# A change to a kernel

A Trainium2 kernel in raw Bass. Each change is traced through the code before it is run; then its result is given, and at the end why.

## The inputs

From the reference program:

~~~python
kernel_name = 'mk_gps_d1_gnn_r8_4f17bc'
~~~

The reference program's inputs, by name, type and shape:

~~~text
x: float32 [1250, 1024]
src: int32 [21250]
dst: int32 [21250]
L0_gnn_W: float32 [1024, 1024]
L0_gnn_b: float32 [1024]
L0_mix_Wq: float32 [1024, 1024]
L0_mix_bq: float32 [1024]
L0_mix_Wk: float32 [1024, 1024]
L0_mix_bk: float32 [1024]
L0_mix_Wv: float32 [1024, 1024]
L0_mix_bv: float32 [1024]
L0_mix_Wo: float32 [1024, 1024]
L0_mix_bo: float32 [1024]
L0_ffn_norm1_w: float32 [1024]
L0_ffn_norm2_w: float32 [1024]
L0_ffn_qkv_w: float32 [3072, 1024]
L0_ffn_qkv_b: float32 [3072]
L0_ffn_out_w: float32 [1024, 1024]
L0_ffn_out_b: float32 [1024]
L0_ffn_gate_w: float32 [8, 1024]
L0_ffn_w1: float32 [8, 256, 1024]
L0_ffn_b1: float32 [8, 256]
L0_ffn_w2: float32 [8, 256, 1024]
L0_ffn_b2: float32 [8, 256]
L0_ffn_w3: float32 [8, 1024, 256]
L0_ffn_b3: float32 [8, 1024]
~~~

## The kernel

This version passes the check below. Parts that the changes do not touch are left out, as marked.

~~~python
import numpy as np
import concourse.bass as bass
from concourse import mybir
from contextlib import ExitStack
F32 = mybir.dt.float32
F32R = mybir.dt.float32r
F16 = mybir.dt.float16
I32 = mybir.dt.int32
ALU = mybir.AluOpType
ACT = mybir.ActivationFunctionType
AX = mybir.AxisListType
N = 1250
D = 1024
TT, TP = 10, 125
KT = D // 128
# ... lines 16 to 19 left out
CH_N = [(0, 512), (512, 512), (1024, 226)]
CH_D = [(0, 512), (512, 512)]
# ... lines 22 to 26 left out
def build(nc, io):
    ctx = ExitStack()
    with ctx:
# ... lines 30 to 53 left out
        for signal, like in (("hi", "lo"), ("e", "m"), ("st1", "st0"), ("slab1", "slab0"), ("sh", "split"), ("rr1", "rr0"), ("rr2", "rr0"), ("rr3", "rr0"),
                             ("rh", "res"), ("in1", "in0"), ("tv", "tr"), ("nb", "tr"), ("rt", "tr"), ("nh", "tr"), ("ms", "sq"),
                             ("rsd", "sq"), ("rmsr", "sq"), ("ag", "var"), ("sd", "var"), ("rc", "var")):
            per_phase[signal] = per_phase[like]
        def before(name):
            ph, _, signal = name.partition("_")
# ... lines 60 to 65 left out
        def sem(name):
            name = before(name)[0]
            if name not in sems:
                sems[name] = ctx.enter_context(nc.semaphore(name))
            return sems[name]
        base = nc.sbuf_base + (-nc.sbuf_base) % 32
        A0 = base
# ... lines 73 to 75 left out
        W0 = RAW0 + 8192
        C0 = W0 + 16384
        cpos = [C0]
        def at(name, shape, dt, off):
            return nc.alloc_sbuf_tensor_at(name, shape, dt, offset=off, align_bytes=16)
        def const(name, cols, dt=F32):
# ... lines 82 to 88 left out
        def scratch(name, rows, cols, dt=F32):
# ... lines 90 to 92 left out
        PS = ctx.enter_context(nc.psum_tensor("products", [128, 2, 1536], F32))
        PX = ctx.enter_context(nc.psum_tensor("small_products", [128, 2, 512], F32))
        T1 = at("work1", [128, 1024], F32, W0)
        T2 = at("work2", [128, 1024], F32, W0 + 4096)
        HI = at("stage_hi", [128, 1024], F32R, W0 + 8192)
        LO = at("stage_lo", [128, 1024], F32R, W0 + 12288)
# ... lines 99 to 104 left out
        b1 = const("b1_col", 16)
        b2 = const("b2_col", 16)
        n1w = const("norm1_col", KT)
        n2w = const("norm2_col", KT)
        stat6 = const("stat6", 12)
        mv = const("mean_var", 2)
        rstd = const("rstd", 1)
        mean_all = const("x1_mean", TT)
        rstd_all = const("x1_rstd", TT)
        dis = const("deg_inv_sqrt", TT)
        zr = const("z_recip", 2)
        small = const("small", 8)
# ... lines 117 to 121 left out
        wk = weights("wk", KT * D, B0)
        wg = weights("wg", KT * D, A0)
        kres = pair("k_resident", TT * D, B0)
        m1T = pair("m1T", KT * D, A0)
        wo = weights("wo", KT * D, B0)
        m3 = pair("m3", KT * D, A0 + 0)
# ... lines 128 to 130 left out
        rT = pair("rT", KT * N, A0)
        wv2 = weights("wv2", KT * D, B0)
        wo2 = weights("wo2", KT * D, A0)
        zT = pair("zT", KT * N, B0)
# ... lines 135 to 147 left out
        ACC = scratch("acc_rows", N, D, F32)
        X1 = scratch("x1_rows", N, D, F32)
        RT = scratch_pair("r_cols", D, N)
# ... lines 151 to 153 left out
        XY = scratch("xy_rows", N, D, F32)
# ... lines 155 to 157 left out
        V, S, P, SP, TE = nc.vector, nc.scalar, nc.gpsimd, nc.sync, nc.tensor
        def wait(eng, name, value):
            if isinstance(value, int) and value <= 0:
                return
            eng.wait_ge(sem(name), before(name)[1] + value)
        def apart(eng):
            eng.sem_inc(sem("apart"), 1)
# ... lines 165 to 173 left out
        def product(out, lhs, rhs, kts, kp, m, chunks, rw, lw=None, last=True, come=None):
            lw = lw or m
# ... lines 176 to 182 stand in the diff
                            end = kt == kts - 1 and l is lhs[1] and last
                            ins = TE.matmul(out[0:m, off:off + n], l[0:kp, kt * lw:kt * lw + m],
                                            r[0:kp, kt * rw + off:kt * rw + off + n], start=first, stop=end)
                        first = False
            return ins
        ends = {}
# ... lines 189 to 195 left out
        ends["q"] = stage_ends("q", 8, 3)
        ends["k"] = stage_ends("k", 10, 2)
        ends["h"] = stage_ends("h", 10, 2)
        ends["m1"] = [("m1_mm", 8), ("m1_lo", 16)]
        ends["m2"] = stage_ends("m2", 8, 2)
        ends["m3"] = [("m3_mm", 8), ("m3_lo", 16), ("ks_col", 1)]
# ... lines 202 to 208 stand in the diff
        ends["op"] = [("op_mm", 10), ("op_rt", 10), ("op_st", 160)]
        ends["gate"] = [("gate_ct", TT), ("gate_st", 16)]
        ends["ex"] = [("ex_mm", 32), ("ex_lo", 48), ("ex_st0", 32 * 24), ("ex_st1", 32 * 24)]
        def copy_words(eng, out, in_):
            ap = [v.bitcast(F32) if v.dtype == F32R else v for v in (out, in_)]
            return eng.dma_start(ap[0], ap[1])
        def ln_store(sp, t):
            wait(sp, "ln_lo", t + 1)
            for part, buf in ((0, HI), (1, LO)):
                copy_words(sp, XN[part][t * TP:(t + 1) * TP, :], buf[0:TP, :]).then_inc(sem("ln_st"), 16)
# ... lines 219 to 223 left out
        def fetch_raw(eng, ph, src, dst, pieces):
            per = pieces // 4
# ... lines 226 to 229 left out
        def store_tile_pair(sp, dst, t, name):
            for part, buf in ((0, HI), (1, LO)):
                copy_words(sp, dst[part].rearrange("(k p) c -> p k c", p=128)[:, :, t * TP:(t + 1) * TP],
                             buf[:, 0:KT * TP].rearrange("p (k c) -> p k c", k=KT)).then_inc(sem(name), 16)
        def row_stream(sp, ph, load, rows_in, rows_out, first=None):
# ... lines 235 to 257 left out
                wait(sp, ph + "_v", 2 * (TT - 1) + (c + 1))
                sums(TT - 1, c)
# ... lines 260 to 271 stand in the diff
        edge_row = at("edge_row", [128, EC], I32, SA)
        edge_pair = at("edge_pair", [128, EC, 2], F32, SA + 704)
# ... lines 274 to 317 left out
        lg = at("logits", [128, 8], F32, A0 + 50112)
        m8 = at("top8", [128, 8], F32, A0 + 50144)
        top_i = at("top_index", [128, 8], mybir.dt.uint32, A0 + 50176)
        top_f = at("top_index_f", [128, 8], F32, A0 + 50208)
        eight = at("expert_number", [128, 8], F32, A0 + 54608)
        mask = at("mask", [128, 8], F32, A0 + 50240)
# ... lines 324 to 329 stand in the diff
        assert A0 + 131072 + 33024 + 4096 <= RAW0
        NT = 2 * TT
        GROUPS = {"c": (8, 10), "b": (4, 8), "a": (0, 4)}
# ... lines 333 to 336 left out
        def group_read(g, b):
            k0, k1 = GROUPS[g]
            v = PS[0:TP, b, 1250:1500] if g == "c" else PX[0:TP, "ab".index(g), 0:4 * TP]
            return v.rearrange("p (k c) -> p k c", k=k1 - k0)
        def pT_part(pb, part, g, j):
            k0, k1 = GROUPS[g]
# ... lines 343 to 345 left out
        def _(sp):
            def load_slab_raw(ph, src, s, b):
                copy_words(sp, RAW[:, b, :], src[s].rearrange("p k m -> p (k m)")).then_inc(sem(f"{ph}_raw{b}"), 16)
# ... lines 349 to 353 left out
            def stream(ph, n, load, store, chunks, used="_mm", ahead=None, late=None):
                per = len(chunks)
                def store_slab(s, b):
                    for c in range(per):
                        q = per * b + c
                        wait(sp, ph + "_lo", s * per + c + 1)
# ... lines 360 to 447 left out
            def mix_first():
                copy_words(sp, bias_a[0:TP, :], io["bo"].partition_broadcast(TP)).then_inc(sem("o_bias"), 16)
                wait(sp, "scattered", 16 * EC)
                copy_words(sp, sorted_e[:, :, :].rearrange("p c e -> p (c e)"),
                           SORTED.rearrange("(p c) e -> p (c e)", p=128)).then_inc(sem("sorted_in"), 16)
                for t in (0, 1):
# ... lines 454 to 478 stand in the diff
                   lambda: fetch_raw(sp, "v", io["Wv2"], wv2, 8))
            copy_words(sp, bias_a[0:TP, :], io["bv2"].partition_broadcast(TP)).then_inc(sem("v2_bias"), 16)
            def store_v(s, c, h):
                for part, buf in ((0, HI), (1, LO)):
                    dst = VR.rearrange("t (h e d) -> t h e d", h=HEADS, e=2)[bass.ds(s * TP, TP), 8 * c:8 * c + 8, part, :]
# ... lines 484 to 487 left out
            def load_head(h, b):
                for part in (0, 1):
                    half = slice(64 * part, 64 * part + 64)
                    copy_words(sp, q_st[b][half, :], QK[part][bass.ds(h * HD, HD), :]).then_inc(sem(f"head{b}"), 16)
                    for dup in (0, 1):
                        copy_words(sp, k_st[b][part][64 * dup:64 * dup + 64, :],
                                     QK[part][bass.ds(h * HD + D, HD), :]).then_inc(sem(f"head{b}"), 16)
# ... lines 495 to 513 left out
                    store_out(HEADS - 2 + b, b, g)
            enter(sp, "att")
# ... lines 516 to 532 stand in the diff
            load_slab_raw("ex", io["W12"], 0, 0)
            wait(sp, "gate_ct", TT)
            copy_words(sp, CTS, combT[0:EXPERTS, :]).then_inc(sem("gate_st"), 16)
# ... lines 536 to 575 left out
        def _(pool):
# ... lines 577 to 592 left out
                                ALU.subtract).then_inc(sem("k_res"), 1)
# ... lines 594 to 626 left out
            P.tensor_tensor(L[0][1][:, 0:1024], RAW[:, 0, :], L[0][0][:, 0:1024].bitcast(F32),
                            ALU.subtract).then_inc(sem("gate_split"), 1)
            enter(pool, "gate")
            for r in rounds(pool, EXPERTS):
                for j in range(2):
                    for b in (0, 1):
                        wait(pool, f"ex_raw{b}", 32 * r + 16 * j + 16)
                        wait(pool, "ex_mm", 4 * r + 2 * j + b - 1)
# ... lines 635 to 637 left out
                        P.tensor_tensor(L[b][1][:, 0:1024], RAW[:, b, :], L[b][0][:, 0:1024].bitcast(F32),
                                        ALU.subtract).then_inc(sem("ex_split"), 1)
# ... lines 640 to 642 left out
        def _(pe):
            def slabs(ph, n, slab_unit, kts, kp, m, rhs, rw, chunks, per_ev, ev, split, prev=None, come=None):
                for r in rounds(pe, n // 2):
                    for b in (0, 1):
                        if split:
                            wait(pe, ph + "_split", 2 * r + b + 1)
                        else:
                            wait(pe, f"{ph}_slab{b}", slab_unit * r + slab_unit)
                        wait(pe, ph + ev, per_ev * (2 * r + b - 1))
                        start = isinstance(r, int)
                        if prev and start:
                            wait(pe, prev[0], prev[1] - (1 - b) * prev[2])
# ... lines 655 to 660 stand in the diff
                wait(pe, ph + "_tv", t)
                for f in range(KT):
                    ins = TE.transpose(PX[:, f // 4, (f % 4) * TP:(f % 4) * TP + TP],
                                       src[0:TP, f * 128:f * 128 + 128], ident[0:TP, 0:TP])
                ins.then_inc(sem(ph + "_tr"), 1)
# ... lines 666 to 668 left out
            slabs("q", 8, 0, KT, 128, 128, xnT, N, CH_N, 3, "_psf", True)
            wait(pe, "edges", 48)
            wait(pe, "sort_tile_n", 1)
# ... lines 672 to 679 stand in the diff
            for off, n in CH_D:
                for kt in range(TT):
                    for part in (0, 1):
                        ins = TE.matmul(PS[:, 0, off:off + n], ones_r[0:TP, :], kres[part][0:TP, kt * D + off:kt * D + off + n],
                                        start=kt == 0 and part == 0, stop=kt == TT - 1 and part == 1)
# ... lines 685 to 696 stand in the diff
                for b in (0, 1):
                    wait(pe, f"mix_slab{b}", 32 * r + 32)
                    wait(pe, "mix_v", 2 * (2 * r + b - 1))
                    for kt in range(KT):
# ... lines 701 to 703 left out
                    product(PS[:, b, :], L[b], m3, KT, 128, TP, CH_D, D).then_inc(sem("mix_mm"), 1)
# ... lines 705 to 716 left out
            for i in range(TT):
                for j in range(TT):
                    ins = TE.matmul(PX[0:TP, 0, 2 * i:2 * i + 2], counts[0:TP, j, i * TP:i * TP + TP],
                                    ones2[0:TP, :], start=j == 0, stop=j == TT - 1)
# ... lines 721 to 738 stand in the diff
                if j % TT == 0:
                    wait(pe, f"head{hb}", 112 * r + 112 * (j // NT + 1))
# ... lines 741 to 747 left out
            def transpose_probs(r, j, g):
                n, b = r * NT + j, j % 2
                k0, k1 = GROUPS[g]
# ... lines 751 to 784 left out
            transpose_probs(end, NT - 1, "b")
            transpose_probs(end, NT - 2, "a")
# ... lines 787 to 801 stand in the diff
            for t in range(TT):
                wait(pe, "gate_log", 1)
                wait(pe, "gate_lg", t)
                TE.transpose(PX[0:TP, 0, 0:8], logT[0:8, t * TP:t * TP + TP], ident[0:8, 0:8]).then_inc(sem("gate_tr"), 1)
                wait(pe, "gate_comb", t + 1)
                wait(pe, "gate_ct", t)
                TE.transpose(PX[0:8, 1, 0:TP], comb[0:TP, :], ident[0:TP, 0:TP]).then_inc(sem("gate_tc"), 1)
            wait(pe, "gate_ct", TT)
            for r in rounds(pe, EXPERTS):
                for j in range(2):
                    for b in (0, 1):
                        wait(pe, "ex_split", 4 * r + 2 * j + b + 1)
                        wait(pe, ("ex_a", "ex_b")[b], 3 * (2 * r + j))
                        product(PS[:, b, :], L[b], zT, KT, 128, 128, CH_N, N).then_inc(sem("ex_mm"), 1)
            enter(pe, "ex")
            wait(pe, "b3_in", 16)
            for r in rounds(pe, TT // 2):
                for b in (0, 1):
# ... lines 820 to 826 stand in the diff
                    ins.then_inc(sem("w3_mm"), 1)
        @block.scalar
        def _(act):
            def stage_hi(ph, n, chunks, src):
                per = len(chunks)
                for r in rounds(act, n // 2):
                    for b in (0, 1):
                        for c in range(per):
# ... lines 835 to 838 left out
                            wait(act, ph + "_val", g + 1)
                            wait(act, f"{ph}_st{h}", 32 * (r * per + q // 2))
                            S.copy(HI[0:rows, 512 * h:512 * h + w], src[0:rows, 512 * h:512 * h + w])\
                                .then_inc(sem(ph + "_hi"), 1)
            def resident_raw_hi(ph, dst, pieces):
                for j in range(pieces):
                    wait(act, f"{ph}_rr{4 * j // pieces}", 16)
                    cols = slice(j * D, (j + 1) * D)
                    S.copy(dst[0][:, cols], dst[2][:, cols]).then_inc(sem(ph + "_rh"), 1)
            for t in range(TT):
                wait(act, "ln_var", t + 1)
                S.activation(rstd[0:TP, :], small[0:TP, 0:1], ACT.Sqrt).then_inc(sem("ln_sd"), 1)
                wait(act, "ln_nb", t + 1)
                wait(act, "ln_st", 64 * t)
                S.copy(HI[0:TP, :], nb[t % 2][0:TP, :]).then_inc(sem("ln_hi"), 1)
# ... lines 854 to 857 left out
            def stage_elu(ph, n, chunks, rows):
                per = len(chunks)
# ... lines 860 to 893 left out
            S.activation(dis[0:TP, :], PX[0:TP, 0, 0:2 * TT].rearrange("p (t e) -> p t e", e=2)[:, :, 0],
                         ACT.Sqrt).then_inc(sem("deg_sd"), 1)
            enter(act, "deg")
            cv = counts[:, :, :]
            def gnn_slab(t):
                b = t % 2
                wait(act, "gnn_mm", t - 1)
# ... lines 901 to 920 stand in the diff
                for b in (0, 1):
                    for c, (off, w) in enumerate(CH_N):
                        q, h = 3 * b + c, (3 * b + c) % 2
                        g = r * 6 + q
                        cols = slice(512 * h, 512 * h + w)
# ... lines 926 to 929 left out
                        S.activation(T1[:, cols], PS[:, b, off:off + w], ACT.Identity,
                                     bias=bqk[:, bass.ds(2 * r + b, 1)]).then_inc(sem("qk_psf"), 1)
                        wait(act, "qk_psf", g + 1)
# ... lines 933 to 938 left out
                        S.copy(HI[:, cols], T2[:, cols]).then_inc(sem("qk_hi"), 1)
# ... lines 940 to 956 left out
            def output_copy(r, j):
# ... lines 958 to 960 left out
                S.copy(o_tmp[0:64, 250 * pb:250 * pb + 250], PX[64:128, 0, 0:250]).then_inc(sem("att_oc"), 1)
            def output_hi(r, j):
# ... lines 963 to 966 left out
                S.copy(o_hi[0:64, oc], o_sum[0:64, oc]).then_inc(sem("att_ohi"), 1)
# ... lines 968 to 988 left out
            output_copy(end, NT - 1)
# ... lines 990 to 1005 stand in the diff
            for t in range(TT):
                wait(act, "gate_top", t + 1)
                S.activation(ex8[0:TP, :], lg[0:TP, :], ACT.Exp, bias=nm1[0:TP, 0:1]).then_inc(sem("gate_e8"), 1)
                wait(act, "gate_tc", t + 1)
                S.copy(combT[0:8, t * TP:t * TP + TP], PX[0:8, 1, 0:TP]).then_inc(sem("gate_ct"), 1)
# ... lines 1011 to 1026 stand in the diff
            enter(act, "ex")
            resident_raw_hi("w3", w3, 16)
        @block.vector
        def _(dve):
            P_SUB = ALU.subtract
            V.memset(ones2[:, :], 1.0).then_inc(sem("ones2_ready"), 1)
            def stage_lo(ph, r, per, q, g, src, cols, rows):
                wait(dve, ph + "_hi", g + 1)
                wait(dve, f"{ph}_st{q % 2}", 32 * (r * per + q // 2))
                V.tensor_tensor(LO[0:rows, cols], src[0:rows, cols], HI[0:rows, cols].bitcast(F32), P_SUB)\
                    .then_inc(sem(ph + "_lo"), 1)
# ... lines 1038 to 1043 left out
            def stats(ph, t, src):
                for k in range(2):
                    V.bn_stats(stat6[0:TP, 6 * k:6 * k + 6], src[0:TP, 512 * k:512 * k + 512]).then_inc(sem(ph + "_bn"), 1)
                wait(dve, ph + "_bn", 2 * t + 2)
                V.bn_aggr(mv[0:TP, :], stat6[0:TP, :]).then_inc(sem(ph + "_ag"), 1)
                wait(dve, ph + "_ag", t + 1)
                V.tensor_scalar(small[0:TP, 0:1], mv[0:TP, 1:2], LN_EPS, None, ALU.add).then_inc(sem(ph + "_var"), 1)
                wait(dve, ph + "_sd", t + 1)
                V.reciprocal(small[0:TP, 1:2], rstd[0:TP, :]).then_inc(sem(ph + "_rc"), 1)
                wait(dve, ph + "_rc", t + 1)
# ... lines 1054 to 1076 left out
            def elu(ph, n, chunks, rows, first):
                per = len(chunks)
# ... lines 1079 to 1092 left out
                                                   ALU.max, ALU.add).then_inc(sem(ph + "_val"), 1)
# ... lines 1094 to 1098 left out
                    .then_inc(sem("q_psf"), 1)
# ... lines 1100 to 1177 left out
                    .then_inc(sem("k_psf"), 1)
# ... lines 1179 to 1181 left out
            def plain(ph, n, chunks, rows, first):
                per = len(chunks)
# ... lines 1184 to 1197 left out
                        .then_inc(sem(ph + "_val"), 1)
# ... lines 1199 to 1211 left out
                                .then_inc(sem(ph + "_lo"), 1)
# ... lines 1213 to 1216 left out
                                       PS[:, b, off:off + w], ALU.mult, ALU.add).then_inc(sem("m2_val"), 1)
# ... lines 1218 to 1277 left out
            V.reciprocal(dis[0:TP, :], dis[0:TP, :]).then_inc(sem("deg_r"), 1)
# ... lines 1279 to 1283 left out
            def gnn_slab(t):
                b = t % 2
                wait(dve, "gnn_sh", t + 1)
                V.tensor_tensor(L[b][1][0:TP, 0:TT * TP].rearrange("p (k c) -> p k c", k=TT),
                                counts[0:TP, :, t * TP:t * TP + TP],
                                L[b][0][0:TP, 0:TT * TP].rearrange("p (k c) -> p k c", k=TT).bitcast(F32), P_SUB)\
                    .then_inc(sem("gnn_slab"), 1)
            def rms(ph, t, src, dst):
                wait(dve, ph + "_sq", t + 1)
                V.tensor_scalar(small[0:TP, 3:4], small[0:TP, 2:3], 1.0 / D, RMS_EPS, ALU.mult, ALU.add)\
                    .then_inc(sem(ph + "_ms"), 1)
                wait(dve, ph + "_rsd", t + 1)
                V.reciprocal(small[0:TP, 5:6], small[0:TP, 4:5]).then_inc(sem(ph + "_rmsr"), 1)
                wait(dve, ph + "_rmsr", t + 1)
                V.tensor_scalar(dst[0:TP, :], src[0:TP, :], small[0:TP, 5:6], None, ALU.mult).then_inc(sem(ph + "_nb"), 1)
            def weighted(ph, t, w, dst):
                wait(dve, ph + "_tr", t + 1)
                wait(dve, ph + "_rt", t)
                V.tensor_tensor(dst[:, :].rearrange("p (a k c) -> p a k c", a=2, k=4),
                                PX[:, :, 0:4 * TP].rearrange("p a (k c) -> p a k c", k=4),
# ... lines 1304 to 1328 stand in the diff
                for b in (0, 1):
                    for c, (off, w) in enumerate(CH_N):
                        q = 3 * b + c
                        g = r * 6 + q
                        cols = slice(512 * (q % 2), 512 * (q % 2) + w)
                        wait(dve, "qk_psf", g + 1)
                        V.tensor_tensor(T2[:, cols], T1[:, cols], cosT[:, off:off + w], ALU.mult).then_inc(sem("qk_c"), 1)
                        wait(dve, "qk_rot", g + 1)
                        V.tensor_tensor(T3[:, cols], T3[:, cols], sinT[:, off:off + w], ALU.mult).then_inc(sem("qk_s"), 1)
                        wait(dve, "qk_s", g + 1)
                        V.tensor_tensor(T2[:, cols], T2[:, cols], T3[:, cols], ALU.add).then_inc(sem("qk_val"), 1)
# ... lines 1340 to 1346 left out
            def row_max(r, j):
                n, b = r * NT + j, j % 2
                wait(dve, "att_sc", n + 1)
                V.reduce_max(mx[0:TP, b:b + 1], PS[0:TP, b, 0:N], AX.X).then_inc(sem("att_mx"), 1)
# ... lines 1351 to 1399 left out
            output_sum(end, NT - 1)
            output_lo(end, NT - 1)
# ... lines 1402 to 1427 stand in the diff
                wait(dve, "gate_tr", t + 1)
                wait(dve, "gate_e8", t)
# ... lines 1430 to 1433 left out
                V.tensor_scalar(nm1[0:TP, 0:1], m8[0:TP, 0:1], -1.0, None, ALU.mult).then_inc(sem("gate_top"), 1)
# ... lines 1435 to 1440 left out
                V.scalar_tensor_tensor(mask[0:TP, :], eight[0:TP, :], top_f[0:TP, 1:2], mask[0:TP, :],
                                       ALU.is_equal, ALU.add).then_inc(sem("gate_c"), 1)
                wait(dve, "gate_c", 8 * t + 5)
                wait(dve, "gate_e8", t + 1)
                V.tensor_tensor(comb[0:TP, :], ex8[0:TP, :], mask[0:TP, :], ALU.mult).then_inc(sem("gate_c"), 1)
                wait(dve, "gate_c", 8 * t + 6)
                V.reduce_sum(small[0:TP, 0:1], comb[0:TP, :], AX.X).then_inc(sem("gate_c"), 1)
                wait(dve, "gate_c", 8 * t + 7)
                V.reciprocal(small[0:TP, 1:2], small[0:TP, 0:1]).then_inc(sem("gate_c"), 1)
                wait(dve, "gate_c", 8 * t + 8)
                V.tensor_scalar(comb[0:TP, :], comb[0:TP, :], small[0:TP, 1:2], None, ALU.mult).then_inc(sem("gate_comb"), 1)
# ... lines 1452 to 1454 left out
            for r in rounds(dve, EXPERTS):
                for j in range(2):
                    for c, (off, w) in enumerate(CH_N):
                        q = 3 * j + c
                        g = r * 6 + q
                        cols = slice(512 * (q % 2), 512 * (q % 2) + w)
# ... lines 1461 to 1467 stand in the diff
                            .then_inc(sem("ex_val"), 1)
                        wait(dve, "ex_val", g + 1)
                        stage_lo("ex", r, 3, q, g, T2, cols, 128)
            enter(dve, "ex")
            resident_raw_lo("w3", w3, 16)
            for r in rounds(dve, TT // 2):
                for b in (0, 1):
                    wait(dve, "w3_mm", 2 * r + b + 1)
                    for c in (0, 1):
# ... lines 1477 to 1479 left out
                        V.tensor_tensor(T1[0:TP, cols], T2[0:TP, cols], PS[0:TP, b, cols], ALU.add).then_inc(sem("w3_v"), 1)
# ... lines 1481 to 1487 left out
def kernel(x, src, dst, L0_gnn_W, L0_gnn_b, L0_mix_Wq, L0_mix_bq, L0_mix_Wk, L0_mix_bk, L0_mix_Wv, L0_mix_bv,
# ... lines 1489 to 1492 left out
    def slabs(w):
        w = np.asarray(w)
        return w.reshape(-1, 128, KT, 128).transpose(0, 3, 2, 1)
# ... lines 1496 to 1521 left out
~~~

## The check

Each version is built for the chip and then run in the instruction-level simulator with its race detector on. The run must end, and the outputs must be finite and agree with the reference within bounds. A version can fail by a data race, a semaphore race, a deadlock, NaN or inf, wrong values, a read of memory that it has not written, or a refusal by the build. The simulator fills memory that was never written with NaN and refuses most reads of bytes that still belong to an earlier tile. The race detector takes semaphore waits and drains, with what follows from them, as order. Queue order serves between TensorE's matmuls and transposes, except in the row-tile case below; on another engine it does not order a compute instruction's write after an earlier compute instruction's read, whatever the distance. It also counts as data races, when nothing orders them, two engines on one PSUM bank and 32-partition quadrant, reads included; two matmuls from different row tiles of one tiling mode into one bank and quadrant; and two Pool instructions in which different Q7 cores both read or both write the same 16 partitions, the cores being counted from each operand's start partition. A wait on an engine's compute instruction covers its earlier compute instructions. Most reads of SBUF or PSUM bytes last written under another tensor's name are refused, padding included.

## Change 1, to the kernel above

~~~diff
--- before.py
+++ after.py
@@ -176,7 +176,7 @@
             first, ins = True, None
             for kt in range(kts):
                 if come:
-                    wait(TE, come[0], come[1] * (kt + 1))
+                    come(kt)
                 for l, rs in ((lhs[0], (rhs[0], rhs[1])), (lhs[1], (rhs[0],))):
                     for r in rs:
                         for off, n in chunks:
@@ -202,7 +202,7 @@
         ends["mix"] = [("mix_mm", 10), ("mix_v", 20), ("mix_st0", 160), ("mix_st1", 160)]
         ends["adj"] = [("adj_ev", GRANULES)]
         ends["deg"] = [("deg_scaled", 1)]
-        ends["gnn"] = [("gnn_mm", 10), ("gnn_rt", 10), ("gnn_st", 16 * 30)]
+        ends["gnn"] = [("gnn_mm", 10), ("gnn_rt", 10), ("gnn_st", 320), ("gnn_sx", 160)]
         ends["qk"] = stage_ends("qk", 16, 3)
         ends["v"] = stage_ends("v", 10, 2)
         ends["att"] = [("att_pv", 80), ("att_olo", 80), ("att_st0", 32 * 40), ("att_st1", 32 * 40)]
@@ -260,12 +260,13 @@
         EX1 = B0 + 65536
         nb = [at(f"norm{b}", [128, D], F32, EX1 + 4096 * b) for b in range(2)]
         tv = at("transposed", [128, KT * TP], F32, EX1 + 8192)
-        EX2 = A0 + 50016 + (-(A0 + 50016)) % 32
+        EX2 = A0 + 80000 - 16384
         nb9 = [at(f"rnorm{b}", [128, D], F32, EX2 + 4096 * b) for b in range(2)]
         tv9 = at("rtransposed", [128, KT * TP], F32, EX2 + 8192)
         u9 = at("u_rows", [128, D], F32, EX2 + 12288)
         EX3 = A0 + 65536
-        nb13 = [at("znorm", [128, D], F32, EX3)] * 2
+        nb13 = [at("znorm0", [128, D], F32, EX3), at("znorm1", [128, D], F32, W0 + 8192)]
+        x_op = [T2, at("work2_other", [128, 1024], F32, W0 + 12288)]
         tv13 = at("ztransposed", [128, KT * TP], F32, EX3 + 4096)
         bias_a2 = at("bias_rows_a2", [128, D], F32, EX3 + 8192)
         SA = A0 + 65536 + 8192 + 512
@@ -324,6 +325,7 @@
         ex8 = at("exp8", [128, 8], F32, A0 + 50272)
         nm1 = at("neg_top", [128, 8], F32, A0 + 50304)
         comb = at("comb", [128, 8], F32, A0 + 50336 + 4096)
+        silu = [at(f"silu{j}", [128, N], F32, A0 + 54656 + 5024 * j) for j in range(2)]
         LG = [pair(f"gslab{b}", 16 * TP, A0 + 131072 + 16000 * b) for b in range(2)]
         ct_tile = [at(f"ct_tile{b}", [128, 128], F32, A0 + 131072 + 32000 + 512 * b) for b in range(2)]
         b3r = at("b3_rows", [128, D], F32, A0 + 131072 + 33024)
@@ -454,25 +456,36 @@
                     rows_resident(HR, hres, t, "gnn_full")
             row_stream(sp, "mix", slab_mix_and_h, io["x"], ACC, mix_first)
             enter(sp, "deg")
-            for t in range(TT):
-                b = t % 2
-                if t >= 1:
-                    wait(sp, "gnn_x1", t)
-                copy_words(sp, T2[0:TP, :], ACC[t * TP:(t + 1) * TP, :]).then_inc(sem("gnn_acc"), 16)
-                wait(sp, "gnn_x1", t + 1)
-                copy_words(sp, X1[t * TP:(t + 1) * TP, :], T1[0:TP, :]).then_inc(sem("gnn_st"), 16)
-                wait(sp, "gnn_rt", t + 1)
-                store_tile_pair(sp, RT, t, "gnn_st")
+            def rt_part(name, part, k0, k1, c0, c1):
+                copy_words(sp, rT[part][:, :].rearrange("p (k c) -> p k c", k=KT)[:, k0:k1, c0:c1],
+                           RT[part].rearrange("(k p) c -> p k c", p=128)[:, k0:k1, c0:c1]).then_inc(sem(name), 16)
+            early = 7
+            for t in range(TT + 2):
+                if t < TT:
+                    if t >= 1:
+                        wait(sp, "gnn_x1", t)
+                    copy_words(sp, T2[0:TP, :], ACC[t * TP:(t + 1) * TP, :]).then_inc(sem("gnn_acc"), 16)
+                    wait(sp, "gnn_x1", t + 1)
+                    copy_words(sp, X1[t * TP:(t + 1) * TP, :], T1[0:TP, :]).then_inc(sem("gnn_sx"), 16)
+                if t >= 2:
+                    wait(sp, "gnn_rt", t - 1)
+                    store_tile_pair(sp, RT, t - 2, "gnn_st")
+                if t == early + 1:
+                    wait(sp, "gnn_slab", TT)
+                    wait(sp, "gnn_st", 32 * early)
+                    rt_part("qk_early", 0, 0, KT, 0, early * TP)
+                    rt_part("qk_early", 1, 0, KT // 2, 0, early * TP)
             def raw_qk(s, b):
                 load_slab_raw("qk", io["Wqk"], s, b)
             for b in (0, 1):
                 raw_qk(b, b)
             enter(sp, "gnn")
+            for part in (0, 1):
+                rt_part("qk_half", part, 0, KT // 2, early * TP, N)
+            rt_part("qk_full", 0, KT // 2, KT, early * TP, N)
+            rt_part("qk_full", 1, KT // 2, KT, 0, N)
             for t, k in ((cosT, "cos"), (sinT, "sin")):
                 copy_words(sp, t[:, :], io[k]).then_inc(sem("rope_tables"), 16)
-            for part in (0, 1):
-                copy_words(sp, rT[part][:, :].rearrange("p (k c) -> p k c", k=KT),
-                             RT[part].rearrange("(k p) c -> p k c", p=128)).then_inc(sem("qk_full"), 16)
             def slab_v(s, b):
                 load_slab("v", RT, s, b, KT, 128, TP)
             stream("qk", 16, raw_qk, store_pair("qk", QK, 128, CH_N, 128), CH_N, "_split", lambda b: slab_v(b, b),
@@ -516,17 +529,19 @@
             load_slab("op", AT, 0, 0, KT, 128, TP)
             fetch_raw(sp, "op", io["Wo2"], wo2, 8)
             copy_words(sp, bias_a2[0:TP, :], io["ob"].partition_broadcast(TP)).then_inc(sem("ob_bias"), 16)
+            def load_x1(t):
+                copy_words(sp, x_op[t % 2][0:TP, :], X1[t * TP:(t + 1) * TP, :]).then_inc(sem(f"op_x1{t % 2}"), 16)
+            load_x1(0)
             for t in range(TT):
                 if t + 1 < TT:
                     if t >= 1:
                         wait(sp, "op_mm", t)
                     load_slab("op", AT, t + 1, (t + 1) % 2, KT, 128, TP)
-                if t >= 1:
-                    wait(sp, "op_xy", t)
-                copy_words(sp, T2[0:TP, :], X1[t * TP:(t + 1) * TP, :]).then_inc(sem("op_x1"), 16)
+                    if t >= 1:
+                        wait(sp, "op_st", 16 * t)
+                    load_x1(t + 1)
                 wait(sp, "op_xy", t + 1)
-                copy_words(sp, XY[t * TP:(t + 1) * TP, :], T2[0:TP, :]).then_inc(sem("op_st"), 16)
-                wait(sp, "op_st", 16 * (t + 1))
+                copy_words(sp, XY[t * TP:(t + 1) * TP, :], x_op[t % 2][0:TP, :]).then_inc(sem("op_st"), 16)
             copy_words(sp, RAW[:, 0, :], io["gate"].rearrange("p k m -> p (k m)")).then_inc(sem("gate_raw0"), 16)
             load_slab_raw("ex", io["W12"], 1, 1)
             wait(sp, "gate_split", 1)
@@ -655,6 +670,10 @@
                         ins = product(PS[:, b, :], L[b], rhs, kts, kp, m, chunks, rw,
                                       come=come if start and b == 0 else None)
                         ins.then_inc(sem(ph + "_mm"), 1)
+            def made(signal, per):
+                def come(kt):
+                    wait(pe, signal, per * (kt + 1))
+                return come
             wait(pe, "consts", 16 * 8)
             def transposes(ph, src, t):
                 wait(pe, ph + "_nb", t + 1)
@@ -672,8 +691,8 @@
             TE.matmul(PX[0:TP, 0, 0:TT], below[0:TP, 0:TP], tile_n[0:TP, :], start=True, stop=True)
             TE.matmul(PX[0:TP, 1, 0:TT], ones_r[0:TP, 0:TP].bitcast(F32), tile_n[0:TP, :], start=True, stop=True)\
                 .then_inc(sem("sort_sums"), 1)
-            slabs("k", 10, 32, KT, 128, TP, wk, D, CH_D, 2, "_psf", False, ("q_psf", 24, 3), ("k_res", 1))
-            slabs("h", 10, 32, KT, 128, TP, wg, D, CH_D, 2, "_val", False, ("k_psf", 20, 2), ("h_res", 1))
+            slabs("k", 10, 32, KT, 128, TP, wk, D, CH_D, 2, "_psf", False, ("q_psf", 24, 3), made("k_res", 1))
+            slabs("h", 10, 32, KT, 128, TP, wg, D, CH_D, 2, "_val", False, ("k_psf", 20, 2), made("h_res", 1))
             wait(pe, "h_val", 20)
             wait(pe, "m1_full", 32 * TT)
             wait(pe, "ones_ready", 1)
@@ -685,12 +704,12 @@
             ins.then_inc(sem("ks_mm"), 1)
             wait(pe, "ks_v", 1)
             slabs("m1", 8, 32, TT, TP, 128, kres, D, CH_D, 2, "_lo", False)
-            slabs("m2", 8, 0, KT, 128, 128, m1T, D, CH_D, 2, "_val", True, ("m1_lo", 16, 2), ("m1_lo", 2))
+            slabs("m2", 8, 0, KT, 128, 128, m1T, D, CH_D, 2, "_val", True, ("m1_lo", 16, 2), made("m1_lo", 2))
             for f in range(KT):
                 ins = TE.transpose(PX[:, f // 4, (f % 4) * 128:(f % 4) * 128 + 128], ksb[:, f * 128:f * 128 + 128],
                                    ident[:, :])
             ins.then_inc(sem("ks_tr"), 1)
-            slabs("m3", 8, 32, KT, 128, 128, wo, D, CH_D, 2, "_lo", False, ("m2_val", 16, 2), ("m3_res", 1))
+            slabs("m3", 8, 32, KT, 128, 128, wo, D, CH_D, 2, "_lo", False, ("m2_val", 16, 2), made("m3_res", 1))
             wait(pe, "m3_lo", 16)
             wait(pe, "ks_col", 1)
             for r in rounds(pe, TT // 2):
@@ -721,18 +740,22 @@
             ins.then_inc(sem("deg_mm"), 1)
             enter(pe, "deg")
             wait(pe, "gnn_full", 32 * TT)
-            for t in range(TT + 1):
+            for t in range(TT + 2):
                 if t < TT:
                     b = t % 2
                     wait(pe, "gnn_slab", t + 1)
                     wait(pe, "gnn_x1", t - 1)
                     product(PS[:, b, :], L[b], hres, TT, TP, TP, CH_D, D).then_inc(sem("gnn_mm"), 1)
-                if t >= 1:
-                    transposes("gnn", nb9[(t - 1) % 2], t - 1)
+                if t >= 2:
+                    transposes("gnn", nb9[t % 2], t - 2)
             wait(pe, "gnn_x1", 10)
-            wait(pe, "qk_full", 32)
-            slabs("qk", 16, 0, KT, 128, 128, rT, N, CH_N, 3, "_psf", True)
-            slabs("v", 10, 32, KT, 128, TP, wv2, D, CH_D, 2, "_val", False, ("qk_psf", 48, 3), ("v_res", 1))
+            wait(pe, "qk_early", 32)
+            wait(pe, "qk_half", 32)
+            def second_half(kt):
+                if kt == KT // 2:
+                    wait(pe, "qk_full", 32)
+            slabs("qk", 16, 0, KT, 128, 128, rT, N, CH_N, 3, "_psf", True, come=second_half)
+            slabs("v", 10, 32, KT, 128, TP, wv2, D, CH_D, 2, "_val", False, ("qk_psf", 48, 3), made("v_res", 1))
             wait(pe, "v_val", 20)
             def scores(r, j):
                 n, b, hb = r * NT + j, j % 2, j // TT % 2
@@ -787,15 +810,15 @@
             transpose_probs(end, NT - 1, "a")
             values(end, NT - 1)
             enter(pe, "att")
-            for t in range(TT + 1):
+            for t in range(TT + 2):
                 if t < TT:
                     b = t % 2
                     wait(pe, f"op_slab{b}", 32 * (t // 2 + 1))
                     wait(pe, "op_y", t - 1)
                     product(PS[:, b, :], L[b], wo2, KT, 128, TP, CH_D, D,
-                            come=("op_res", 1) if t == 0 else None).then_inc(sem("op_mm"), 1)
-                if t >= 1:
-                    transposes("op", nb13[0], t - 1)
+                            come=made("op_res", 1) if t == 0 else None).then_inc(sem("op_mm"), 1)
+                if t >= 2:
+                    transposes("op", nb13[t % 2], t - 2)
             enter(pe, "op")
             wait(pe, "gate_split", 1)
             product(PS[:, 0, :], L[0], zT, KT, 128, 128, CH_N, N).then_inc(sem("gate_mm"), 1)
@@ -820,7 +843,7 @@
                     wait(pe, f"w3_slab{b}", 48 * r + 48)
                     wait(pe, "w3_v", 2 * (2 * r + b - 1))
                     product(PS[:, b, :], LG[b], w3, 2 * KT, 128, TP, CH_D, D, last=False,
-                            come=("w3_res", 1) if isinstance(r, int) and b == 0 else None)
+                            come=made("w3_res", 1) if isinstance(r, int) and b == 0 else None)
                     for off, n in CH_D:
                         ins = TE.matmul(PS[0:TP, b, off:off + n], ct_tile[b][0:EXPERTS, 0:TP],
                                         b3r[0:EXPERTS, off:off + n], start=False, stop=True)
@@ -901,20 +924,22 @@
                 S.copy(L[b][0][0:TP, 0:TT * TP].rearrange("p (k c) -> p k c", k=TT),
                        cv[0:TP, :, t * TP:t * TP + TP]).then_inc(sem("gnn_sh"), 1)
             gnn_slab(0)
-            for t in range(TT):
+            for t in range(TT + 2):
                 if t + 1 < TT:
                     gnn_slab(t + 1)
-                wait(act, "gnn_var", t + 1)
-                S.activation(rstd[0:TP, :], small[0:TP, 0:1], ACT.Sqrt).then_inc(sem("gnn_sd"), 1)
-                wait(act, "gnn_u", t + 1)
-                wait(act, "gnn_tr", t - 1)
-                S.activation(nb9[t % 2][0:TP, :], u9[0:TP, :], ACT.Square, accum_out=small[0:TP, 2:3])\
-                    .then_inc(sem("gnn_sq"), 1)
-                wait(act, "gnn_ms", t + 1)
-                S.activation(small[0:TP, 4:5], small[0:TP, 3:4], ACT.Sqrt).then_inc(sem("gnn_rsd"), 1)
-                wait(act, "gnn_tv", t + 1)
-                wait(act, "gnn_st", 48 * t)
-                S.copy(HI[:, 0:KT * TP], tv9[:, :]).then_inc(sem("gnn_nh"), 1)
+                if t < TT:
+                    wait(act, "gnn_var", t + 1)
+                    S.activation(rstd[0:TP, :], small[0:TP, 0:1], ACT.Sqrt).then_inc(sem("gnn_sd"), 1)
+                    wait(act, "gnn_u", t + 1)
+                    wait(act, "gnn_tr", t - 1)
+                    S.activation(nb9[t % 2][0:TP, :], u9[0:TP, :], ACT.Square, accum_out=small[0:TP, 2:3])\
+                        .then_inc(sem("gnn_sq"), 1)
+                    wait(act, "gnn_ms", t + 1)
+                    S.activation(small[0:TP, 4:5], small[0:TP, 3:4], ACT.Sqrt).then_inc(sem("gnn_rsd"), 1)
+                if t >= 2:
+                    wait(act, "gnn_tv", t - 1)
+                    wait(act, "gnn_st", 32 * (t - 2))
+                    S.copy(HI[:, 0:KT * TP], tv9[:, :]).then_inc(sem("gnn_nh"), 1)
             enter(act, "gnn")
             wait(act, "consts", 128)
             for r in rounds(act, 8):
@@ -990,16 +1015,18 @@
             output_hi(end, NT - 1)
             enter(act, "att")
             resident_raw_hi("op", wo2, 8)
-            for t in range(TT):
-                wait(act, "op_y", t + 1)
-                wait(act, "op_tr", t)
-                S.activation(nb13[0][0:TP, :], T1[0:TP, :], ACT.Square, accum_out=small[0:TP, 2:3])\
-                    .then_inc(sem("op_sq"), 1)
-                wait(act, "op_ms", t + 1)
-                S.activation(small[0:TP, 4:5], small[0:TP, 3:4], ACT.Sqrt).then_inc(sem("op_rsd"), 1)
-                wait(act, "op_tv", t + 1)
-                S.copy(zT[0][:, :].rearrange("p (k c) -> p k c", k=KT)[:, :, t * TP:(t + 1) * TP],
-                       tv13[:, :].rearrange("p (k c) -> p k c", k=KT)).then_inc(sem("op_nh"), 1)
+            for t in range(TT + 2):
+                if t < TT:
+                    wait(act, "op_y", t + 1)
+                    wait(act, "op_tr", t - 1)
+                    S.activation(nb13[t % 2][0:TP, :], T1[0:TP, :], ACT.Square, accum_out=small[0:TP, 2:3])\
+                        .then_inc(sem("op_sq"), 1)
+                    wait(act, "op_ms", t + 1)
+                    S.activation(small[0:TP, 4:5], small[0:TP, 3:4], ACT.Sqrt).then_inc(sem("op_rsd"), 1)
+                if t >= 2:
+                    wait(act, "op_tv", t - 1)
+                    S.copy(zT[0][:, :].rearrange("p (k c) -> p k c", k=KT)[:, :, (t - 2) * TP:(t - 1) * TP],
+                           tv13[:, :].rearrange("p (k c) -> p k c", k=KT)).then_inc(sem("op_nh"), 1)
             enter(act, "op")
             wait(act, "gate_mm", 1)
             S.copy(logT[0:8, :], PS[0:8, 0, 0:N]).then_inc(sem("gate_log"), 1)
@@ -1011,16 +1038,16 @@
             enter(act, "op")
             for r in rounds(act, EXPERTS):
                 for j in range(2):
+                    wait(act, "ex_mm", 4 * r + 2 * j + 1)
+                    wait(act, "ex_b", 6 * r + 3 * (j - 1))
+                    apart(act)
+                    for off, w in CH_N:
+                        S.activation(silu[j][:, off:off + w], PS[:, 0, off:off + w], ACT.Silu,
+                                     bias=b1[:, bass.ds(2 * r + j, 1)]).then_inc(sem("ex_a"), 1)
                     for c, (off, w) in enumerate(CH_N):
                         q, h = 3 * j + c, (3 * j + c) % 2
                         g = r * 6 + q
                         cols = slice(512 * h, 512 * h + w)
-                        if c == 0:
-                            wait(act, "ex_mm", 4 * r + 2 * j + 1)
-                        wait(act, "ex_b", g - 1)
-                        apart(act)
-                        S.activation(T1[:, cols], PS[:, 0, off:off + w], ACT.Silu,
-                                     bias=b1[:, bass.ds(2 * r + j, 1)]).then_inc(sem("ex_a"), 1)
                         wait(act, "ex_val", g + 1)
                         wait(act, f"ex_st{h}", 32 * (r * 3 + q // 2))
                         S.copy(HI[:, cols], T2[:, cols]).then_inc(sem("ex_hi"), 1)
@@ -1304,25 +1331,28 @@
                                 w[:, :].rearrange("p (a k) -> p a k", a=2).unsqueeze(3).broadcast_to([128, 2, 4, TP]),
                                 ALU.mult).then_inc(sem(ph + "_tv"), 1)
             gnn_slab(0)
-            for t in range(TT):
+            for t in range(TT + 2):
                 if t + 1 < TT:
                     gnn_slab(t + 1)
-                b = t % 2
-                wait(dve, "gnn_acc", 16 * (t + 1))
-                wait(dve, "gnn_mm", t + 1)
-                wait(dve, "gnn_st", 48 * t)
-                V.scalar_tensor_tensor(T1[0:TP, :], PS[0:TP, b, 0:D], dis[0:TP, t:t + 1], T2[0:TP, :],
-                                       ALU.mult, ALU.add).then_inc(sem("gnn_x1"), 1)
-                wait(dve, "gnn_x1", t + 1)
-                stats("gnn", t, T1)
-                V.tensor_copy(mean_all[0:TP, t:t + 1], mv[0:TP, 0:1])
-                V.tensor_copy(rstd_all[0:TP, t:t + 1], small[0:TP, 1:2])
-                V.tensor_scalar(u9[0:TP, :], T1[0:TP, :], mv[0:TP, 0:1], small[0:TP, 1:2], ALU.subtract, ALU.mult)\
-                    .then_inc(sem("gnn_u"), 1)
-                rms("gnn", t, u9, nb9[b])
-                weighted("gnn", t, n1w, tv9)
-                wait(dve, "gnn_nh", t + 1)
-                V.tensor_tensor(LO[:, 0:KT * TP], tv9[:, :], HI[:, 0:KT * TP].bitcast(F32), P_SUB).then_inc(sem("gnn_rt"), 1)
+                if t < TT:
+                    b = t % 2
+                    wait(dve, "gnn_acc", 16 * (t + 1))
+                    wait(dve, "gnn_mm", t + 1)
+                    wait(dve, "gnn_sx", 16 * t)
+                    V.scalar_tensor_tensor(T1[0:TP, :], PS[0:TP, b, 0:D], dis[0:TP, t:t + 1], T2[0:TP, :],
+                                           ALU.mult, ALU.add).then_inc(sem("gnn_x1"), 1)
+                    wait(dve, "gnn_x1", t + 1)
+                    stats("gnn", t, T1)
+                    V.tensor_copy(mean_all[0:TP, t:t + 1], mv[0:TP, 0:1])
+                    V.tensor_copy(rstd_all[0:TP, t:t + 1], small[0:TP, 1:2])
+                    V.tensor_scalar(u9[0:TP, :], T1[0:TP, :], mv[0:TP, 0:1], small[0:TP, 1:2], ALU.subtract, ALU.mult)\
+                        .then_inc(sem("gnn_u"), 1)
+                    rms("gnn", t, u9, nb9[b])
+                if t >= 2:
+                    weighted("gnn", t - 2, n1w, tv9)
+                    wait(dve, "gnn_nh", t - 1)
+                    V.tensor_tensor(LO[:, 0:KT * TP], tv9[:, :], HI[:, 0:KT * TP].bitcast(F32), P_SUB)\
+                        .then_inc(sem("gnn_rt"), 1)
             enter(dve, "gnn")
             wait(dve, "rope_tables", 32)
             for r in rounds(dve, 8):
@@ -1402,26 +1432,28 @@
             enter(dve, "att")
             resident_raw_lo("op", wo2, 8)
             wait(dve, "ob_bias", 16)
-            for t in range(TT):
-                b = t % 2
-                wait(dve, "op_x1", 16 * (t + 1))
-                V.tensor_scalar(T1[0:TP, :], T2[0:TP, :], mean_all[0:TP, t:t + 1], rstd_all[0:TP, t:t + 1],
-                                ALU.subtract, ALU.mult).then_inc(sem("op_u"), 1)
-                wait(dve, "op_u", t + 1)
-                V.tensor_tensor(T1[0:TP, :], T1[0:TP, :], bias_a2[0:TP, :], ALU.add).then_inc(sem("op_ub"), 1)
-                wait(dve, "op_ub", t + 1)
-                wait(dve, "op_mm", t + 1)
-                V.tensor_tensor(T1[0:TP, :], T1[0:TP, :], PS[0:TP, b, 0:D], ALU.add).then_inc(sem("op_y"), 1)
-                wait(dve, "op_y", t + 1)
-                V.tensor_tensor(T2[0:TP, :], T2[0:TP, :], T1[0:TP, :], ALU.add).then_inc(sem("op_xy"), 1)
-                rms("op", t, T1, nb13[0])
-                weighted("op", t, n2w, tv13)
-                wait(dve, "op_nh", t + 1)
-                tile = slice(t * TP, (t + 1) * TP)
-                V.tensor_tensor(zT[1][:, :].rearrange("p (k c) -> p k c", k=KT)[:, :, tile],
-                                tv13[:, :].rearrange("p (k c) -> p k c", k=KT),
-                                zT[0][:, :].rearrange("p (k c) -> p k c", k=KT)[:, :, tile].bitcast(F32), P_SUB)\
-                    .then_inc(sem("op_rt"), 1)
+            for t in range(TT + 2):
+                if t < TT:
+                    b = t % 2
+                    wait(dve, f"op_x1{b}", 16 * (t // 2 + 1))
+                    V.tensor_scalar(T1[0:TP, :], x_op[b][0:TP, :], mean_all[0:TP, t:t + 1], rstd_all[0:TP, t:t + 1],
+                                    ALU.subtract, ALU.mult).then_inc(sem("op_u"), 1)
+                    wait(dve, "op_u", t + 1)
+                    V.tensor_tensor(T1[0:TP, :], T1[0:TP, :], bias_a2[0:TP, :], ALU.add).then_inc(sem("op_ub"), 1)
+                    wait(dve, "op_ub", t + 1)
+                    wait(dve, "op_mm", t + 1)
+                    V.tensor_tensor(T1[0:TP, :], T1[0:TP, :], PS[0:TP, b, 0:D], ALU.add).then_inc(sem("op_y"), 1)
+                    wait(dve, "op_y", t + 1)
+                    V.tensor_tensor(x_op[b][0:TP, :], x_op[b][0:TP, :], T1[0:TP, :], ALU.add).then_inc(sem("op_xy"), 1)
+                    rms("op", t, T1, nb13[b])
+                if t >= 2:
+                    weighted("op", t - 2, n2w, tv13)
+                    wait(dve, "op_nh", t - 1)
+                    tile = slice((t - 2) * TP, (t - 1) * TP)
+                    V.tensor_tensor(zT[1][:, :].rearrange("p (k c) -> p k c", k=KT)[:, :, tile],
+                                    tv13[:, :].rearrange("p (k c) -> p k c", k=KT),
+                                    zT[0][:, :].rearrange("p (k c) -> p k c", k=KT)[:, :, tile].bitcast(F32), P_SUB)\
+                        .then_inc(sem("op_rt"), 1)
             enter(dve, "op")
             wait(dve, "gate_iota", 1)
             for t in range(TT):
@@ -1461,7 +1493,8 @@
                         if c == 0:
                             wait(dve, "ex_mm", 4 * r + 2 * j + 2)
                         wait(dve, "ex_a", g + 1)
-                        V.scalar_tensor_tensor(T2[:, cols], PS[:, 1, off:off + w], b2[:, bass.ds(2 * r + j, 1)], T1[:, cols],
+                        V.scalar_tensor_tensor(T2[:, cols], PS[:, 1, off:off + w], b2[:, bass.ds(2 * r + j, 1)],
+                                               silu[j][:, off:off + w],
                                                ALU.add, ALU.mult).then_inc(sem("ex_b"), 1)
                         wait(dve, "ex_b", g + 1)
                         V.tensor_tensor(T2[:, cols], T2[:, cols], combB[:, r, off:off + w], ALU.mult)\
~~~

### Trace

1. The hunks in order, without judgement.
 - `product` calls `come(kt)`. `made(signal, per)` builds those callables on PE.
 - `ends["gnn"]`: `gnn_st` 480 becomes 320, and `gnn_sx` 160 is new.
 - EX2 moves to A0+63616. `nb13` becomes two buffers (EX3, W0+8192). `x_op` is T2 (W0+4096) and W0+12288. `silu[0..1]` is at A0+54656 and A0+59680.
 - SP gnn: the pair store trails by 2. Early, half and full loads of rT use `qk_early`, `qk_half`, `qk_full`.
 - SP op: `load_x1` prefetches with `op_x10`, `op_x11`.
 - PE gnn and op: transposes trail by 2 (PX). qk takes `come=second_half`.
 - Act gnn and op: the HI or zT copy trails by 2. Act ex: three Silu calls go first, into `silu[j]`.
 - DVE gnn and op: `weighted` and the LO subtraction trail by 2. DVE ex reads `silu[j]`.

2. `come`. The old form waited `come[1] * (kt + 1)`, and `made` waits `per * (kt + 1)`. The k, h, m2, m3, v, op and w3 calls keep their signals. Equivalent.

3. gnn, circular wait? Act at t waits `gnn_tr` t-1, which is transposes(t-2) in PE trip t. These need `gnn_nb` t-1 (DVE trip t-2) and `gnn_tv` t-2 (DVE trip t-1). DVE trip t then waits `gnn_sq` t+1, which Act can give. At t=2 the values are tr 1, nb 1, tv 0. At t=11, transposes(9) needs nb 10 and tv 9, and tv 9 comes from weighted(8) in DVE trip 10. No cycle.

4. gnn staging. Act writes HI after `gnn_st` 32*(t-2), so the stores of tiles 0..t-3 have landed. Store t-2 needs `gnn_rt` t-1, which follows this copy, so the value is met exactly. `gnn_sx` 16*t orders the T1 rewrite after the stores of trips below t. `tv9` is rewritten after `gnn_rt` t-2 and after `gnn_nh` of the earlier tile. These close.

5. gnn, DVE rewriting its own operands. In trip t the last instruction of `rms` reads u9 and small[5]. With `weighted` trailing, `gnn_tr` no longer covers it in trips 0 and 1. The next u9 write comes after `wait(dve, "gnn_x1", t + 1)` in the next trip. That is a wait on a later DVE instruction, which covers the multiply. T1's last gnn reader is the u9 `tensor_scalar`; Act waits `gnn_u` before Square and DVE waits `gnn_sq`, so the T1 rewrite is ordered as well.

6. Early rT load. At t=8 SP waits `gnn_slab` 10 and `gnn_st` 224. Stores 0..6 are issued by then (7*32=224), matching 7*TP=875 columns. gnn_slab(9) is issued at the head of DVE trip 8, so the wait can be met. Part 0 spans A0..A0+40000. Part 1, k 0..3, ends at A0+60000, below nb9 at A0+63616, and u9 ends at exactly A0+80000. The remainder follows `enter(sp, "gnn")`. PE reads k 0..3 after early and half, and k 4..7 after `qk_full` 32 at kt 4. Covered. The placement of `counts` and the body of `before` are left out.

7. op, SP side. `load_x1(t+1)` overwrites the buffer of tile t-1 after `wait(sp, "op_st", 16 * t)`: at t=1, store 0 has landed. DVE waits `op_x1{b}` 16*(t//2+1); the load of tile t+2 cannot be issued before `op_xy` t+1, so the count is clean. W0+8192 and W0+12288 are the HI and LO bytes, and the printed op code uses neither name. nb13[b] is written by Square before the transposes read it.

8. op, DVE rewriting T1. Trip 0 ends in `rms("op", 0, T1, nb13[0])`, whose last instruction is `V.tensor_scalar(dst[0:TP, :], src[0:TP, :], small[0:TP, 5:6], ...)` with src = T1, incrementing `op_nb` to 1. Which wait stands between this read and the T1 write of trip 1? The `if t >= 2` block is skipped. Trip 1 begins with `wait(dve, "op_x11", 16)` and then `V.tensor_scalar(T1[0:TP, :], x_op[b]...)`. The DMA behind `op_x11` is `load_x1(1)`, issued by SP in its trip 0 before `wait(sp, "op_xy", 1)`, so it carries no news of DVE's multiply. The wait on `op_u` 2 stands after the write.

9. Could an earlier wait cover it? `op_rmsr` 1 precedes the multiply. `op_sq` 1 covers only Act's Square read. Formerly `weighted` waited `op_tr` 1, PE having waited `op_nb` 1, and that covered the multiply before trip 1; the skew removes it for this trip. Queue order on VectorE does not count for a write after an earlier read. Unordered.

10. The next boundaries. Before trip 2 the wait is `op_x10` 32. load_x1(2) follows `op_mm` 1 and `op_st` 16, which reflect `op_xy` 1 only, not the multiply of trip 1. The same gap exists. From trip 2 on, `op_nh` t-1 rests on Act's `op_tv` t-1, which is issued on DVE after the multiply of trip t, so later boundaries close. gnn differs because its `gnn_u` is the last T1 read and is waited for through Act.

11. The other op buffers. small[5] is rewritten after `op_u` and `op_y` self-waits, which cover the previous multiply. The x_op add is covered by the `op_rmsr` wait. Act's Square into nb13[t%2] waits `op_tr` t-1, so transposes(t-2) are done. tv13 is guarded by `op_rt` and `op_nh`. Only T1 is open.

12. ex. Silu at (r, j) waits `ex_b` 6r+3(j-1), exactly the count after the read of `silu[j]` in round r-1. DVE waits `ex_a` g+1. The buffers end at A0+64704, below A0+65536. PE's reuse of PS[:,0] waits `ex_a` 3*(2r+j). Sound.

13. Weighing. Nothing printed deadlocks, and arithmetic is unchanged. The T1 write after read at the op boundaries 0→1 and 1→2 has no ordering on any schedule, so the race detector is expected to report it. The unseen `per_phase` table could matter for the changed `gnn_st` total, but no printed line shows that. The forecast is a data race on T1 in the op phase.

Verdict before the run: it fails with a data race (chance of passing: 7 in 100).

### Result

The version failed with a data race.

~~~text
RaceCondition: Single-core race (core 0)
WRITE(work1_49) without proper synchronization with prior op READ(work1_49) which is DVE instruction #2504, but this WRITE is only synchronized with DVE instructions through #2503.
Prior Instruction I-15338 : DVE TensorScalarPtr wait:S[rmsr]>=11 out=[dt.float32@znorm0_124_set:[[1024, 125], [1, 1024]]] in=[dt.float32@work1_49_set:[[1024, 125], [1, 1024]], dt.float32@small_73_set+5:[[8, 125], [1, 1]]] op0=AluOpType.mult reverse0=False op1=AluOpType.bypass reverse1=False apply_transpose=False is_tensor_scalar_addr=False is_scalar_tensor_tensor=False is_tensor_tensor_scan=False negate_second_output=False  update:S[nb]++1
Current Instruction I-15340 : DVE TensorScalarPtr wait:S[op_x11]>=16 out=[dt.float32@work1_49_set:[[1024, 125], [1, 1024]]] in=[dt.float32@work2_other_126_set:[[1024, 125], [1, 1024]], dt.float32@x1_mean_69_set+1:[[10, 125], [1, 1]], dt.float32@x1_rstd_70_set+1:[[10, 125], [1, 1]]] op0=AluOpType.subtract reverse0=False op1=AluOpType.mult reverse1=False apply_transpose=False is_tensor_scalar_addr=False is_scalar_tensor_tensor=False is_tensor_tensor_scan=False negate_second_output=False  update:S[op_u]++1
~~~

## Trying a fix

Steps 8 to 10 found this fault. The prior read is the `op_nb` multiply of trip 0 (`rmsr` 11, DVE #2504); the current write is trip 1's T1 `tensor_scalar`, whose `op_x11` 16 orders DVE only through #2503. A DVE wait on `op_nb` t before each T1 write supplies both missing orders.

~~~diff
--- before.py
+++ after.py
@@ -1437,4 +1437,5 @@
                     b = t % 2
                     wait(dve, f"op_x1{b}", 16 * (t // 2 + 1))
+                    wait(dve, "op_nb", t)
                     V.tensor_scalar(T1[0:TP, :], x_op[b][0:TP, :], mean_all[0:TP, t:t + 1], rstd_all[0:TP, t:t + 1],
                                     ALU.subtract, ALU.mult).then_inc(sem("op_u"), 1)
~~~

At trip t the multiply of trip t-1 has raised `op_nb` to t, so the wait can be met and covers the last T1 read; at t=0 the helper returns without waiting. The increment of trip t follows the wait, so the count is clean and no cycle arises. No space or total changes. The remaining risk is a second fault in op or ex, such as the reused HI and LO bytes or the `silu` buffers, where left-out lines could matter; the printed waits there close. Chance of passing: 85 in 100.

The patched version passed the check.

The pass confirms that `wait(dve, "op_nb", t)` closes the reported race; the patched version was not run on a chip. One sentence before that run is wrong: `op_x11` 16 does not order DVE through #2503. As step 8 says, `load_x1(1)` is issued before SP's wait on `op_xy` 1. The order through #2503, the reciprocal of `rms`, comes from DVE's own wait on `op_rmsr` before the multiply. The patch cures the fault. Each trip writes T1 three times, and the wait stands before the first, which is enough. It gives up only the chance to begin that write before the previous multiply is complete. From trip 3 on, the earlier `op_nh` wait already gives this order. The printed code shows no further place to mend.

## Why change 1 failed

The deciding rule is the check's: outside TensorE, queue order does not order a compute instruction's write after an earlier compute instruction's read. In the starting kernel `weighted` ran in the same trip and waited through PE for the multiply. Whether a chip would be harmed is unclear. The Trainium skill's page "VectorE: DVE Perf Modes" reports stale same-engine reads after writes without a semaphore, which is another hazard than this write after a read.

The trace in hindsight. Steps 8 and 9 decided it, and they hold. One number is false: step 12's "The buffers end at A0+64704". `silu[1]` starts at A0+59680 and holds 1250 × 4 = 5000 bytes, so it ends at A0+64680; the bound still closes. The second boundary, in step 10, recounts correctly, but the failing run stopped at the first. The patched version orders it with the same wait at t = 2. Step 6 partly rests on `enter` and the placement of `counts`, both left out. The pass bears out, in the simulator and as a whole, the gnn skew, the early `rT` loads, the `x_op` prefetch and the `silu` buffers; no run tested one of them alone.

To carry over. When a software pipeline delays a stage, list the waits that leave the first trips with it, and check whether one of them alone ordered the engine's last read of a single buffer before its next write; a prefetched DMA's semaphore need not carry that order.
